# A change to a kernel

A Trainium2 kernel in Tile for eight cores. Each change is traced through the code before it is run; then its result is given, and at the end why.

## The inputs

From the reference program:

~~~python
kernel_name = 'mk_sandwich_d1_jaxref_r8_27681c'
~~~

The reference program's inputs, by name, type and shape, before any split over the cores:

~~~text
L0_attn_x: bfloat16 [16, 256, 256]
L0_attn_wq_codes: bfloat16 [256, 2048]
L0_attn_wq_scales: bfloat16 [8, 2048]
L0_attn_bq: bfloat16 [2048]
L0_attn_wk_codes: bfloat16 [256, 2048]
L0_attn_wk_scales: bfloat16 [8, 2048]
L0_attn_bk: bfloat16 [2048]
L0_attn_wv_codes: bfloat16 [256, 2048]
L0_attn_wv_scales: bfloat16 [8, 2048]
L0_attn_bv: bfloat16 [2048]
L0_attn_wo_codes: bfloat16 [2048, 256]
L0_attn_wo_scales: bfloat16 [64, 256]
L0_attn_bo: bfloat16 [256]
L0_ffn_gate_weight: bfloat16 [64, 256]
L0_ffn_Wg: bfloat16 [64, 176, 256]
L0_ffn_Wu: bfloat16 [64, 176, 256]
L0_ffn_Wd: bfloat16 [64, 256, 176]
L0_ffn_Sg: bfloat16 [352, 256]
L0_ffn_Su: bfloat16 [352, 256]
L0_ffn_Sd: bfloat16 [256, 352]
~~~

## The kernel

This version passes the check below. Parts that the changes do not touch are left out, as marked.

~~~python
import math
import concourse.bass as bass
from concourse import mybir
from concourse.masks import make_identity
FP = mybir.dt.float32
BF = mybir.dt.bfloat16
U32 = mybir.dt.uint32
I32 = mybir.dt.int32
I16 = mybir.dt.int16
ALU = mybir.AluOpType
ACT = mybir.ActivationFunctionType
AX = mybir.AxisListType
PSUM = bass.MemoryType.PSUM
DRAM = bass.MemoryType.DRAM
RG = [list(range(8))]
# ... lines 16 to 24 left out
def kernel(tc, ins, outs):
    nc = tc.nc
    out = outs[0]
    pid = nc.partition_id()
    V, S, G, T = nc.vector, nc.scalar, nc.gpsimd, nc.tensor
    dma = nc.sync.dma_start
    x = ins["L0_attn_x"]
    SCALE = 1.0 / math.sqrt(128.0)
    with (
        tc.sbuf_pool(name="per", bufs=1) as per,
        tc.tile_pool(name="wk", bufs=2) as wk,
        tc.tile_pool(name="dr", bufs=1, space=DRAM) as dr,
    ):
        pa_cm = tc.tile_pool(name="pa", bufs=1)
        pa = pa_cm.__enter__()
        ps_cm = tc.tile_pool(name="ps", bufs=2, space=PSUM)
        ps = ps_cm.__enter__()
        def psg(shape, dt=FP, name="g"):
            return ps.tile(shape, dt, tag="g", bufs=2, name=name)
        xt = per.tile([128, 4, 256], BF, name="xt")
        for i2 in range(2):
            dma(
                out=xt[:, 2 * i2 : 2 * i2 + 2, :],
                in_=x[bass.ds(pid + 8 * i2, 1)].rearrange("b (t p) d -> p (b t) d", p=128),
            )
        braw = per.tile([32, 128], BF, name="braw")
        dma(out=braw[0:16], in_=ins["L0_attn_bq"].rearrange("(h d) -> h d", d=128))
        dma(out=braw[16:32], in_=ins["L0_attn_bk"].rearrange("(h d) -> h d", d=128))
        bvb = pa.tile([128, 2048], BF, name="bvb")
        wqkv = {n: [] for n in "qkv"}
        for hg in range(4):
            cs = slice(hg * 512, hg * 512 + 512)
            for n in "qkv":
                w = pa.tile([128, 2, 512], BF, name=f"w{n}{hg}")
                sc = pa.tile([128, 2, 512], BF, tag="sc", bufs=5, name="sc")
                dma(out=w[:], in_=ins[f"L0_attn_w{n}_codes"].rearrange("(k p) f -> p k f", p=128)[:, :, cs])
                sv = ins[f"L0_attn_w{n}_scales"].rearrange("(k b) f -> b k f", b=4)[:, :, cs]
                for b in range(4):
                    dma(out=sc[32 * b : 32 * b + 32], in_=sv[b : b + 1].to_broadcast([32, 2, 512]))
                (G if n == "v" else V).tensor_tensor(w[:], w[:], sc[:], ALU.mult)
                wqkv[n].append(w)
            if hg == 0:
                dma(out=bvb[:], in_=ins["L0_attn_bv"].rearrange("(o f) -> o f", o=1).to_broadcast([128, 2048]))
        wo = per.tile([128, 16, 256], BF, name="wo")
        wosc = pa.tile([128, 16, 256], BF, name="sco")
        dma(out=wo[:], in_=ins["L0_attn_wo_codes"].rearrange("(k p) f -> p k f", p=128))
        sv = ins["L0_attn_wo_scales"].rearrange("(k b) f -> b k f", b=4)
        for b in range(4):
            dma(out=wosc[32 * b : 32 * b + 32], in_=sv[b : b + 1].to_broadcast([32, 16, 256]))
        bo = per.tile([1, 256], BF, name="bo")
        dma(out=bo[:], in_=ins["L0_attn_bo"].rearrange("(o f) -> o f", o=1))
        gwr = per.tile([64, 256], BF, name="gwr")
        dma(out=gwr[:], in_=ins["L0_ffn_gate_weight"][:, :])
        sgr = per.tile([88, 4, 256], BF, name="sgr")
        sur = per.tile([88, 4, 256], BF, name="sur")
        sdr = per.tile([128, 2, 352], BF, name="sdr")
        dma(out=sgr[:], in_=ins["L0_ffn_Sg"].rearrange("(k p) f -> p k f", p=88))
        dma(out=sur[:], in_=ins["L0_ffn_Su"].rearrange("(k p) f -> p k f", p=88))
        dma(out=sdr[:], in_=ins["L0_ffn_Sd"].rearrange("(k p) f -> p k f", p=128))
        wgr = per.tile([88, 16, 256], BF, name="wgr")
        wur = per.tile([88, 16, 256], BF, name="wur")
        wdr = per.tile([128, 16, 176], BF, name="wdr")
        dma(out=wgr[:], in_=ins["L0_ffn_Wg"].rearrange("e (k p) f -> p (e k) f", p=88))
        dma(out=wur[:], in_=ins["L0_ffn_Wu"].rearrange("e (k p) f -> p (e k) f", p=88))
        dma(out=wdr[:], in_=ins["L0_ffn_Wd"].rearrange("e (k p) f -> p (e k) f", p=128))
        mhalf = per.tile([128, 4], FP, name="mhalf")
        G.memset(mhalf[:], -0.5)
        def rstd_of(mv, n, name):
            r = wk.tile([128, n], FP, tag="rstd", name=name)
            G.tensor_scalar(r[:], mv[:, :, 1], EPS, None, ALU.add)
            G.tensor_tensor(r[:], r[:], mhalf[:, 0:n], ALU.pow)
            return r
        def stats(mv, i, src):
            st = wk.tile([128, 6], FP, tag="bst", bufs=4, name="bst")
            V.bn_stats(st[:], src)
            V.bn_aggr(mv[:, i, :], st[:])
        ident = per.tile([128, 128], BF, name="ident")
# ... lines 102 to 105 left out
        r0 = rstd_of(mv0, 4, "r0")
# ... lines 107 to 110 left out
        for k in range(2):
            pt = psg([128, 512], BF, name="xTp")
# ... lines 113 to 116 left out
        pt = psg([128, 32], BF, name="bTp")
        T.transpose(pt[:], braw[:], ident[0:32, 0:32])
        S.copy(bqk[:], pt[:])
        identf = per.tile([128, 128], FP, name="identf")
        make_identity(nc, identf[:])
        ones = per.tile([128, 128], BF, name="ones")
        G.memset(ones[:], 1.0)
        tri = per.tile([128, 128], BF, name="tri")
        G.affine_select(out=tri[:], in_=ones[:], pattern=[[1, 128]], compare_op=ALU.is_ge, fill=0.0, base=0, channel_multiplier=-1)
        onesE = per.tile([128, 63], BF, name="onesE")
        G.memset(onesE[:], 0.0)
        G.memset(onesE[:, 31:32], 1.0)
        pcol_i = per.tile([128, 1], I32, name="pcol_i")
        G.iota(pcol_i[:], pattern=[[0, 1]], base=0, channel_multiplier=1)
        pcol = per.tile([128, 1], FP, name="pcol")
        G.tensor_copy(pcol[:], pcol_i[:])
        def fiota(name, shape, pattern, base=0, dt=FP, rr=None, **kw):
            t = per.tile(shape, dt, name=name)
            G.iota(t[:] if rr is None else t[:].rearrange(rr, **kw), pattern=pattern, base=base, channel_multiplier=0, allow_small_or_imprecise_dtypes=True)
            return t
        colE = fiota("colE", [128, 128], [[0, 16], [1, 8]], rr="p (q e) -> p q e", e=8)
        colJ = fiota("colJ", [128, 128], [[1, 16], [0, 8]], rr="p (q e) -> p q e", e=8)
        row_i = per.tile([128, 2], I32, name="row_i")
        V.tensor_scalar(row_i[:, 0:1], pcol_i[:], 7, None, ALU.bitwise_and)
        V.tensor_scalar(row_i[:, 1:2], pcol_i[:], 3, None, ALU.logical_shift_right)
        row = per.tile([128, 2], FP, name="row")
        G.tensor_copy(row[:], row_i[:])
        selE = per.tile([128, 128], BF, name="selE")
        V.tensor_scalar(selE[:], colE[:], row[:, 0:1], None, ALU.is_equal)
        sel = per.tile([128, 128], BF, name="sel")
        V.scalar_tensor_tensor(sel[:], colJ[:], row[:, 1:2], selE[:], ALU.is_gt, ALU.mult)
# ... lines 148 to 156 stand in the diff
        cf = per.tile([32, 4], BF, name="cf")
# ... lines 158 to 165 stand in the diff
        for t in range(4):
            G.memset(vv[:, t, :, 128:129], 1.0)
        oT = per.tile([128, NH, 512], BF, name="oT")
        def qkv(hg):
            for j in range(4):
                h = hg * 4 + j
                for n, dst, bofs in (("q", qT, 0), ("k", kT, 16)):
                    p = psg([128, 512])
                    for k in range(2):
                        T.matmul(p[:], wqkv[n][hg][:, k, j * 128 : j * 128 + 128], xT[:, k, :], start=(k == 0), stop=(k == 1))
                    if n == "q" or j == 3:
                        S.activation(dst[:, h, :], p[:], ACT.Identity, bias=bqk[:, bofs + h : bofs + h + 1])
                    else:
                        V.tensor_scalar(dst[:, h, :], p[:], bqk[:, bofs + h : bofs + h + 1], None, ALU.add)
            for t in range(4):
                p = psg([128, 512])
                for k in range(2):
                    T.matmul(p[:], xT[:, k, t * 128 : t * 128 + 128], wqkv["v"][hg][:, k, :], start=(k == 0), stop=(k == 1))
                V.tensor_tensor(
                    vv[:, t, hg * 4 : hg * 4 + 4, 0:128], p[:].rearrange("p (h d) -> p h d", d=128),
                    bvb[:, hg * 512 : hg * 512 + 512].rearrange("p (h d) -> p h d", d=128), ALU.add,
                )
        def scores(hg, b):
            pT = pa.tile([128, 4, 2, 256], BF, tag="pT", bufs=3, name="pT")
            for jp in range(2):
                sp = ps.tile([128, 2, 2, 256], FP, tag="s", bufs=2, name="sp")
                for jj in range(2):
                    h = hg * 4 + jp * 2 + jj
# ... lines 194 to 198 left out
                S.activation(pT[:, jp * 2 : jp * 2 + 2], sp[:], ACT.Exp, scale=SCALE)
            return pT
        def av(hg, b, pT):
            ons = []
            for qt in range(2):
                op = ps.tile([128, 2, 512], FP, tag="o", bufs=1, name="op")
                for j in range(4):
                    o_ap = op[:, j // 2, (j % 2) * 129 : (j % 2) * 129 + 129]
                    for kt in range(2):
                        T.matmul(
                            o_ap, pT[:, j, kt, qt * 128 : qt * 128 + 128], vv[:, b * 2 + kt, hg * 4 + j, 0:129],
                            start=(kt == 0), stop=(kt == 1),
                        )
                ov = op[:, :, 0:258].rearrange("p a (b d) -> p a b d", d=129)
                rec = wk.tile([128, 2, 2, 1], FP, tag="rec", bufs=4, name="rec")
                V.reciprocal(rec[:], ov[:, :, :, 128:129])
                on = wk.tile([128, 4, 128], BF, tag="on", bufs=4, name="on")
                V.tensor_tensor(
                    on[:].rearrange("p (a b) d -> p a b d", b=2), ov[:, :, :, 0:128],
                    rec[:].to_broadcast([128, 2, 2, 128]), ALU.mult,
                )
                ons.append(on)
            return ons
        def otr(hg, b, ons):
            for qt in range(2):
                tp = psg([128, 4, 128], BF, name="oTp")
                for j in range(4):
                    T.transpose(tp[:, j, :], ons[qt][:, j, :], ident[:])
# ... lines 227 to 279 stand in the diff
            gk = wk.tile([128, 2, 8], FP, tag="gk", name="gk")
            for tt in range(2):
                V.max(gs[:, tt, :], gm[:, tt, :])
            V.tensor_tensor(gk[:], gm[:], gs[:, :, 2:3].to_broadcast([128, 2, 8]), ALU.is_ge)
            em = wk.tile([128, 2, 64], FP, tag="em", name="em")
            V.tensor_tensor(
                em[:].rearrange("p t (g e) -> p t g e", e=8), ex[:].rearrange("p t (g e) -> p t g e", e=8),
                gk[:].unsqueeze(3).to_broadcast([128, 2, 8, 8]), ALU.mult,
            )
# ... lines 289 to 307 stand in the diff
            pT = scores(hg, 0)
            if prev is not None:
# ... lines 310 to 329 stand in the diff
        ps_cm.__exit__(None, None, None)
# ... lines 331 to 514 stand in the diff
            mq = mall[hb][:].rearrange("p r (i e) -> p (r i) e", e=64)
            T.matmul(tq[:], onesE[:, 31 - q : 63 - q], mq[:, j, :], start=(q == 0), stop=(q == 31))
        tqs = pb.tile([32, 64], BF, name="tqs")
        V.tensor_copy(tqs[:], tq[:])
        po = psg([128, 4, 64], name="po")
# ... lines 520 to 605 stand in the diff
~~~

## The check

Each version is built for the chip and then run in the instruction-level simulator with its race detector on. The run must end, and the outputs must be finite and agree with the reference within bounds. A version can fail by a data race, a semaphore race, a deadlock, NaN or inf, wrong values, a read of memory that it has not written, or a refusal by the build. The simulator fills memory that was never written with NaN and refuses most reads of bytes that still belong to an earlier tile. Tile gives a tile its slot at its first write; tiles of one tag take their slots in the order in which the code first writes them, while other ready work may be reordered; a deadlock over slots is found when the kernel is built.

## Change 1, to the kernel above

~~~diff
--- before.py
+++ after.py
@@ -148,9 +148,16 @@
         HM = per.tile([96, 12, 8], BF, name="HM")
         colH = fiota("colH", [96, 96], [[1, 12], [0, 8]], rr="p (q e) -> p q e", e=8)
         V.tensor_scalar(HM[:].rearrange("p a b -> p (a b)"), colH[:], row[0:96, 1:2], None, ALU.is_equal)
+        selX = per.tile([96, 8, 8], BF, name="selX")
+        V.tensor_copy(selX[:], selE[0:96, 0:8].unsqueeze(1).to_broadcast([96, 8, 8]))
+        hi_pos = per.tile([96, 1], FP, name="hi_pos")
+        V.tensor_scalar(hi_pos[:], row[0:96, 1:2], 0.5, None, ALU.is_gt)
+        V.tensor_scalar(selX[:, 0, :], selX[:, 0, :], hi_pos[:], None, ALU.mult)
+        row0 = per.tile([96, 1], FP, name="row0")
+        V.tensor_scalar(row0[:], pcol[0:96], 0.5, None, ALU.is_lt)
         ioH = fiota("ioH", [128, 96], [[1, 12], [0, 8]], dt=I16, rr="p (q e) -> p q e", e=8)
         ioL = fiota("ioL", [128, 64], [[1, 8], [0, 8]], dt=I16, rr="p (q e) -> p q e", e=8)
-        jq = fiota("jq", [128, 16, 64], [[1, 16], [0, 64]], dt=BF)
+        jq = [fiota(f"jq{hb}", [128, 16, 64], [[128, 16], [0, 64]], base=128 + 2048 * hb, dt=BF) for hb in range(2)]
         gtab = fiota("gtab", [32, 8, 4], [[2, 8], [16, 2], [1, 2]], rr="p r (a b) -> p r a b", b=2)
         gown = per.tile([32, 4], FP, name="gown")
         V.tensor_copy(gown[:].rearrange("p (o f) -> p o f", o=1), gtab[:, bass.ds(pid, 1), :])
@@ -158,8 +165,14 @@
         V.tensor_scalar(cf[:], gown[:], pcol[0:32], None, ALU.is_gt)
         coef = per.tile([32, 4, 128], BF, name="coef")
         G.tensor_copy(coef[:], cf[:].unsqueeze(2).to_broadcast([32, 4, 128]))
-        ecol = fiota("ecol", [128, 64], [[1, 64]], base=1)
-        e96 = fiota("e96", [128, 64], [[96, 64]])
+        allx = dr.tile([4224, 320], BF, name="allx")
+        yd = dr.tile([4224, 256], BF, name="yd")
+        zz = per.tile([128, 320], BF, name="zz")
+        G.memset(zz[:], 0.0)
+        dma(out=allx[0:128, :], in_=zz[:])
+        dma(out=yd[:].rearrange("(a p) f -> p a f", p=128), in_=zz[:, 0:256].unsqueeze(1).to_broadcast([128, 33, 256]))
+        A2 = per.tile([8, 96], FP, name="A2")
+        G.memset(A2[:], 0.0)
         qT = pa.tile([128, NH, 512], BF, name="qT")
         kT = pa.tile([128, NH, 512], BF, name="kT")
         vv = pa.tile([128, 4, NH, 132], BF, name="vv")
@@ -227,53 +240,63 @@
                 c0 = b * 256 + qt * 128
                 S.copy(oT[:, hg * 4 : hg * 4 + 4, c0 : c0 + 128], tp[:])
         x1 = per.tile([128, 4, 256], FP, name="x1")
-        xb = per.tile([128, 4, 256], BF, name="xb")
+        xw = per.tile([128, 4, 320], BF, name="xw")
         xbT = per.tile([128, 2, 512], BF, name="xbT")
         mask = per.tile([128, 4, 64], BF, name="mask")
         wts = per.tile([128, 4, 64], FP, name="wts")
         gT = per.tile([128, 2, 64], FP, name="gT")
         mall = [per.tile([128, 8, 128], BF, name=f"mall{b}") for b in range(2)]
-        allx = dr.tile([2, 8, 2, 128, 256], BF, name="allx")
+        def gate_weights():
+            gst = wk.tile([64, 6], FP, tag="gst", name="gst")
+            V.bn_stats(gst[:], gwr[:])
+            gmv = wk.tile([64, 2], FP, tag="gmv", name="gmv")
+            V.bn_aggr(gmv[:], gst[:])
+            gwc = wk.tile([64, 256], FP, tag="gwc", bufs=1, name="gwc")
+            V.tensor_scalar(gwc[:], gwr[:], gmv[:, 0:1], None, ALU.subtract)
+            pt = psg([128, 2, 64], FP, name="gTp")
+            for k in range(2):
+                T.transpose(pt[:, k, :], gwc[:, k * 128 : k * 128 + 128], identf[0:64, 0:64])
+            S.copy(gT[:], pt[:])
         def post(b):
             t0 = 2 * b
+            ts = slice(t0, t0 + 2)
             p = psg([128, 2, 256], name="ap")
             for tt in range(2):
                 t = t0 + tt
                 for h in range(NH):
                     T.matmul(p[:, tt, :], oT[:, h, t * 128 : t * 128 + 128], wo[:, h, :], start=(h == 0), stop=False)
                 T.matmul(p[:, tt, :], ones[0:1, :], bo[:], start=False, stop=True)
+            yield
             mv = wk.tile([128, 2, 2], FP, tag="mv", name="mv")
             for tt in range(2):
                 stats(mv, tt, p[:, tt, :])
             r = rstd_of(mv, 2, "ra")
             for tt in range(2):
                 V.tensor_scalar(x1[:, t0 + tt, :], p[:, tt, :], mv[:, tt, 0:1], r[:, tt : tt + 1], ALU.subtract, ALU.mult)
-            V.tensor_add(x1[:, t0 : t0 + 2, :], x1[:, t0 : t0 + 2, :], xt[:, t0 : t0 + 2, :])
-            mv2 = wk.tile([128, 2, 2], FP, tag="mv2", name="mv2")
-            for tt in range(2):
-                stats(mv2, tt, x1[:, t0 + tt, :])
-            r2 = rstd_of(mv2, 2, "rb")
-            xf = wk.tile([128, 2, 256], FP, tag="xf", bufs=1, name="xf")
-            for tt in range(2):
-                V.tensor_scalar(xf[:, tt, :], x1[:, t0 + tt, :], mv2[:, tt, 0:1], r2[:, tt : tt + 1], ALU.subtract, ALU.mult)
-            G.tensor_copy(xb[:, t0 : t0 + 2, :], xf[:])
+            V.tensor_add(x1[:, ts, :], x1[:, ts, :], xt[:, ts, :])
             xfT = wk.tile([128, 2, 256], FP, tag="xfT", bufs=1, name="xfT")
             pt = psg([128, 2, 256], FP, name="x1Tp")
             for k in range(2):
                 for tt in range(2):
-                    T.transpose(pt[:, k, tt * 128 : tt * 128 + 128], xf[:, tt, k * 128 : k * 128 + 128], identf[:])
+                    T.transpose(pt[:, k, tt * 128 : tt * 128 + 128], x1[:, t0 + tt, k * 128 : k * 128 + 128], identf[:])
             S.copy(xfT[:], pt[:])
+            yield
+            mv2 = wk.tile([128, 2, 2], FP, tag="mv2", name="mv2")
+            for tt in range(2):
+                stats(mv2, tt, x1[:, t0 + tt, :])
+            r2 = rstd_of(mv2, 2, "rb")
             lg = psg([128, 2, 64], name="lg")
             for tt in range(2):
                 for k in range(2):
                     T.matmul(lg[:, tt, :], xfT[:, k, tt * 128 : tt * 128 + 128], gT[:, k, :], start=(k == 0), stop=(k == 1))
             nmx = wk.tile([128, 2], FP, tag="nmx", name="nmx")
             V.tensor_reduce(nmx[:], lg[:], AX.X, ALU.max, negate=True)
+            V.tensor_tensor(nmx[:], nmx[:], r2[:], ALU.mult)
+            yield
             ex = wk.tile([128, 2, 64], FP, tag="ex", name="ex")
             sm = wk.tile([128, 2], FP, tag="sm", name="sm")
             for tt in range(2):
-                S.activation(ex[:, tt, :], lg[:, tt, :], ACT.Exp, bias=nmx[:, tt : tt + 1], accum_out=sm[:, tt : tt + 1])
-            S.copy(xbT[:, :, b * 256 : b * 256 + 256], xfT[:])
+                S.activation(ex[:, tt, :], lg[:, tt, :], ACT.Exp, bias=nmx[:, tt : tt + 1], scale=r2[:, tt : tt + 1], accum_out=sm[:, tt : tt + 1])
             gm = wk.tile([128, 2, 8], FP, tag="gm", name="gm")
             V.tensor_reduce(gm[:], ex[:].rearrange("p t (g e) -> p t g e", e=8), AX.X, ALU.max)
             gs = wk.tile([128, 2, 8], FP, tag="gs", name="gs")
@@ -289,19 +312,86 @@
             es = wk.tile([128, 2, 8], FP, tag="es", name="es")
             for tt in range(2):
                 V.max(es[:, tt, :], em[:, tt, :])
-            V.tensor_tensor(mask[:, t0 : t0 + 2, :], em[:], es[:, :, 5:6].to_broadcast([128, 2, 64]), ALU.is_ge)
+            V.tensor_tensor(mask[:, ts, :], em[:], es[:, :, 5:6].to_broadcast([128, 2, 64]), ALU.is_ge)
             with tc.collective(replica_groups=RG, shared_outs=[mall[b][:]], sems=1) as cc:
                 (rsem,) = cc.sems
-                inc = cc.remote_dma_broadcast_einops(mall[b][:], mask[:, t0 : t0 + 2, :].rearrange("p t e -> p (t e)"), remote_sem=rsem, repeat="R p f -> S p R f")
+                inc = cc.remote_dma_broadcast_einops(mall[b][:], mask[:, ts, :].rearrange("p t e -> p (t e)"), remote_sem=rsem, repeat="R p f -> S p R f")
                 cc.wait_inc(rsem, inc, acquire=[mall[b][:]])
-            with tc.collective(replica_groups=RG, shared_outs=[allx[b]], sems=1) as cc:
-                (rsem,) = cc.sems
-                inc = cc.remote_dma_broadcast_einops(allx[b], xb[:, t0 : t0 + 2, :], remote_sem=rsem, repeat="R p i f -> S R i p f")
-                cc.wait_inc(rsem, inc, acquire=[allx[b]])
             rs = wk.tile([128, 2], FP, tag="rs", name="rs")
             V.reciprocal(rs[:], sm[:])
-            V.tensor_tensor(wts[:, t0 : t0 + 2, :], ex[:], mask[:, t0 : t0 + 2, :], ALU.mult)
-            V.tensor_tensor(wts[:, t0 : t0 + 2, :], wts[:, t0 : t0 + 2, :], rs[:].unsqueeze(2).to_broadcast([128, 2, 64]), ALU.mult)
+            V.tensor_tensor(wts[:, ts, :], ex[:], mask[:, ts, :], ALU.mult)
+            V.tensor_tensor(wts[:, ts, :], wts[:, ts, :], rs[:].unsqueeze(2).to_broadcast([128, 2, 64]), ALU.mult)
+            V.tensor_copy(xw[:, ts, 256:320], wts[:, ts, :])
+            for tt in range(2):
+                V.tensor_scalar(xw[:, t0 + tt, 0:256], x1[:, t0 + tt, :], mv2[:, tt, 0:1], r2[:, tt : tt + 1], ALU.subtract, ALU.mult)
+            ax = allx[128 + b * 2048 : 128 + b * 2048 + 2048, :].rearrange("(r i p) f -> r i p f", r=8, i=2)
+            with tc.collective(replica_groups=RG, shared_outs=[ax], sems=1) as cc:
+                (rsem,) = cc.sems
+                inc = cc.remote_dma_broadcast_einops(ax, xw[:, ts, :], remote_sem=rsem, repeat="R p i f -> S R i p f")
+                cc.wait_inc(rsem, inc, acquire=[ax])
+            yield
+            pt = psg([128, 2, 256], BF, name="xbTp")
+            for k in range(2):
+                for tt in range(2):
+                    T.transpose(pt[:, k, tt * 128 : tt * 128 + 128], xw[:, t0 + tt, k * 128 : k * 128 + 128], ident[:])
+            S.copy(xbT[:, :, b * 256 : b * 256 + 256], pt[:])
+            yield
+        totB = [per.tile([128, 128], BF, name=f"totB{hb}") for hb in range(2)]
+        A = [per.tile([96, 2, 12, 8], BF, name=f"A{hb}") for hb in range(2)]
+        lv = [per.tile([128, 8], FP, name=f"lv{hb}") for hb in range(2)]
+        def route(hb):
+            m8 = wk.tile([128, 16, 8], BF, name="m8", tag="m8", bufs=1)
+            V.tensor_copy(m8[:], mall[hb][:].rearrange("p r (i e) -> p (r i) e", e=64)[:, :, bass.ds(pid * 8, 8)])
+            m8f = m8[:].rearrange("p q e -> p (q e)")
+            pp = psg([128, 128], name="totp")
+            T.matmul(pp[:], m8f, ones[:], start=True, stop=True)
+            V.tensor_copy(totB[hb][:], pp[:])
+            pos = psg([128, 128], name="pos")
+            T.matmul(pos[:], tri[:], m8f, start=True, stop=False)
+            if hb == 1:
+                T.matmul(pos[:], totB[0][:], selE[:], start=False, stop=False)
+            T.matmul(pos[:], totB[hb][:], sel[:], start=False, stop=True)
+            code = wk.tile([128, 3, 128], I16, name="code", tag="code", bufs=1)
+            V.tensor_tensor(code[:, 0, :], pos[:], m8f, ALU.mult)
+            V.tensor_scalar(code[:, 1, :], code[:, 0, :], 3, None, ALU.logical_shift_right)
+            V.tensor_scalar(code[:, 2, :], code[:, 0, :], 7, None, ALU.bitwise_and)
+            yield
+            H = wk.tile([128, 16, 12, 8], BF, name="H", tag="H", bufs=1)
+            L = wk.tile([128, 16, 2, 64], BF, name="L", tag="L", bufs=1)
+            Lo = wk.tile([128, 16, 64], BF, name="Lo", tag="Lo", bufs=1)
+            V.tensor_tensor(
+                Lo[:].rearrange("p q (l e) -> p q l e", e=8),
+                code[:, 2, :].rearrange("p (q e) -> p q e", e=8).unsqueeze(2).to_broadcast([128, 16, 8, 8]),
+                ioL[:].rearrange("p (h e) -> p h e", e=8).unsqueeze(1).to_broadcast([128, 16, 8, 8]), ALU.is_equal,
+            )
+            V.tensor_tensor(
+                H[:], code[:, 1, :].rearrange("p (q e) -> p q e", e=8).unsqueeze(2).to_broadcast([128, 16, 12, 8]),
+                ioH[:].rearrange("p (h e) -> p h e", e=8).unsqueeze(1).to_broadcast([128, 16, 12, 8]), ALU.is_equal,
+            )
+            V.tensor_scalar(L[:, :, 0, :], Lo[:], pcol[:], None, ALU.mult)
+            V.tensor_tensor(L[:, :, 1, :], jq[hb][:], Lo[:], ALU.mult)
+            tk = psg([96, 2, 64], name="tk")
+            for q in range(16):
+                T.matmul(
+                    tk[:].rearrange("p a b -> p (a b)"), H[:, q].rearrange("p a b -> p (a b)"), L[:, q].rearrange("p a b -> p (a b)"),
+                    start=(q == 0), stop=(q == 15),
+                )
+            yield
+            mq = wk.tile([128, 16, 8], FP, name="mq", tag="mq", bufs=1)
+            V.tensor_tensor(mq[:], m8[:], jq[hb][:, :, 0:8], ALU.mult)
+            V.tensor_reduce(lv[hb][:], mq[:].rearrange("p q e -> p e q"), AX.X, ALU.max)
+            tkm = wk.tile([96, 2, 8, 8], FP, name="tkm", tag="tkm", bufs=1)
+            V.tensor_tensor(
+                tkm[:], tk[:].rearrange("p a (l e) -> p a l e", e=8),
+                selX[:].unsqueeze(1).to_broadcast([96, 2, 8, 8]), ALU.mult,
+            )
+            tr = wk.tile([96, 2, 8], FP, name="tr", tag="tr")
+            V.tensor_reduce(tr[:], tkm[:], AX.X, ALU.add)
+            V.tensor_tensor(
+                A[hb][:], tr[:].unsqueeze(2).to_broadcast([96, 2, 12, 8]),
+                HM[:].unsqueeze(1).to_broadcast([96, 2, 12, 8]), ALU.mult,
+            )
+            yield
         prev = None
         for hg in range(4):
             qkv(hg)
@@ -310,20 +400,19 @@
                 otr(hg - 1, 0, prev)
             prev = av(hg, 0, pT)
         V.tensor_tensor(wo[:], wo[:], wosc[:], ALU.mult)
-        pt = psg([128, 2, 64], BF, name="gTp")
-        for k in range(2):
-            T.transpose(pt[:, k, :], gwr[:, k * 128 : k * 128 + 128], ident[0:64, 0:64])
-        S.copy(gT[:], pt[:])
+        gate_weights()
         pT = scores(0, 1)
         otr(3, 0, prev)
         for hg in range(4):
             nxt = scores(hg + 1, 1) if hg < 3 else None
             prev = av(hg, 1, pT)
             if hg == 0:
-                post(0)
+                p0 = post(0)
+            if hg < 3:
+                for _ in range((2, 1, 2)[hg]):
+                    next(p0)
             otr(hg, 1, prev)
             pT = nxt
-        post(1)
         pa_cm.__exit__(None, None, None)
         pb_cm = tc.tile_pool(name="pb", bufs=1, reuse_waits="tile")
         pb = pb_cm.__enter__()
@@ -331,184 +420,140 @@
         ps_cm = tc.tile_pool(name="ps2", bufs=8, space=PSUM, reuse_waits="tile")
         ps = ps_cm.__enter__()
         def psg(shape, dt=FP, name="g"):
-            return ps.tile(shape, dt, tag="g", bufs=8, name=name)
+            return ps.tile(shape, dt, tag="g", bufs=6, name=name)
         wgT = pb.tile([128, 8, 2, 176], BF, name="wgT")
         wuT = pb.tile([128, 8, 2, 176], BF, name="wuT")
         wdT = pb.tile([88, 8, 2, 256], BF, name="wdT")
         sgT = pb.tile([128, 2, 352], BF, name="sgT")
         suT = pb.tile([128, 2, 352], BF, name="suT")
         sdT = pb.tile([88, 4, 256], BF, name="sdT")
-        for e in range(0, 8, 2):
-            for raw, dst in ((wgr, wgT), (wur, wuT)):
-                pt = psg([128, 2, 2, 176], BF, name="wTp")
-                for ee in range(2):
-                    for k in range(2):
-                        for m in range(2):
-                            T.transpose(pt[:, ee, k, m * 88 : m * 88 + 88], raw[:, (e + ee) * 2 + m, k * 128 : k * 128 + 128], ident[0:88, 0:88])
-                S.copy(dst[:, e : e + 2], pt[:])
+        def fill_gu(raw, dst, e):
+            pt = psg([128, 2, 2, 176], BF, name="wTp")
+            for ee in range(2):
+                for k in range(2):
+                    for m in range(2):
+                        T.transpose(pt[:, ee, k, m * 88 : m * 88 + 88], raw[:, (e + ee) * 2 + m, k * 128 : k * 128 + 128], ident[0:88, 0:88])
+            S.copy(dst[:, e : e + 2], pt[:])
+        def fill_d(e):
             pt = psg([88, 2, 2, 256], BF, name="wdTp")
             for ee in range(2):
                 for m in range(2):
                     for k in range(2):
                         T.transpose(pt[:, ee, m, k * 128 : k * 128 + 128], wdr[:, (e + ee) * 2 + k, m * 88 : m * 88 + 88], ident[:])
             S.copy(wdT[:, e : e + 2], pt[:])
-        for raw, dst in ((sgr, sgT), (sur, suT)):
+        def fill_s(raw, dst):
             pt = psg([128, 2, 352], BF, name="sTp")
             for k in range(2):
                 for m in range(4):
                     T.transpose(pt[:, k, m * 88 : m * 88 + 88], raw[:, m, k * 128 : k * 128 + 128], ident[0:88, 0:88])
             S.copy(dst[:], pt[:])
-        pt = psg([88, 4, 256], BF, name="sdTp")
-        for m in range(4):
-            for k in range(2):
-                T.transpose(pt[:, m, k * 128 : k * 128 + 128], sdr[:, k, m * 88 : m * 88 + 88], ident[:])
-        S.copy(sdT[:], pt[:])
-        totB = [None, None]
-        tk = psg([96, 2, 64], name="tk")
-        pos_s = []
-        m8s = []
-        def route(hb):
-            m8 = pb.tile([128, 16, 8], BF, name=f"m8{hb}")
-            V.tensor_copy(m8[:], mall[hb][:].rearrange("p r (i e) -> p (r i) e", e=64)[:, :, bass.ds(pid * 8, 8)])
-            m8f = m8[:].rearrange("p q e -> p (q e)")
-            m8s.append(m8f)
-            pp = psg([128, 128], name="totp")
-            T.matmul(pp[:], m8f, ones[:], start=True, stop=True)
-            totB[hb] = pb.tile([128, 128], BF, name=f"totB{hb}")
-            V.tensor_copy(totB[hb][:], pp[:])
-            pos = psg([128, 128], name="pos")
-            T.matmul(pos[:], tri[:], m8f, start=True, stop=False)
-            if hb == 1:
-                T.matmul(pos[:], totB[0][:], selE[:], start=False, stop=False)
-            T.matmul(pos[:], totB[hb][:], sel[:], start=False, stop=True)
-            p1 = pb.tile([128, 128], FP, name=f"p1{hb}")
-            V.tensor_copy(p1[:], pos[:])
-            pos_s.append(p1)
-            sl = pb.tile([128, 128], FP, name=f"sl{hb}")
-            V.scalar_tensor_tensor(sl[:], p1[:], 95.5, p1[:], ALU.is_lt, ALU.mult)
-            V.tensor_tensor(sl[:], sl[:], m8f, ALU.mult)
-            return sl
-        def onehots(hb, sl):
-            si = pb.tile([128, 128], I16, name=f"si{hb}")
-            V.tensor_scalar(si[:], sl[:], -1.0, None, ALU.add)
-            hi = pb.tile([128, 128], I16, name=f"hi{hb}")
-            lo = pb.tile([128, 128], I16, name=f"lo{hb}")
-            V.tensor_scalar(hi[:], si[:], 3, None, ALU.logical_shift_right)
-            V.tensor_scalar(lo[:], si[:], 7, None, ALU.bitwise_and)
-            H = pb.tile([128, 16, 12, 8], BF, name=f"H{hb}")
-            L = pb.tile([128, 16, 2, 64], BF, name=f"L{hb}")
-            Lo = pb.tile([128, 16, 64], BF, name=f"Lo{hb}")
-            V.tensor_tensor(
-                H[:], hi[:].rearrange("p (q e) -> p q e", e=8).unsqueeze(2).to_broadcast([128, 16, 12, 8]),
-                ioH[:].rearrange("p (h e) -> p h e", e=8).unsqueeze(1).to_broadcast([128, 16, 12, 8]), ALU.is_equal,
-            )
-            V.tensor_tensor(
-                Lo[:].rearrange("p q (l e) -> p q l e", e=8),
-                lo[:].rearrange("p (q e) -> p q e", e=8).unsqueeze(2).to_broadcast([128, 16, 8, 8]),
-                ioL[:].rearrange("p (h e) -> p h e", e=8).unsqueeze(1).to_broadcast([128, 16, 8, 8]), ALU.is_equal,
-            )
-            V.tensor_scalar(L[:, :, 0, :], Lo[:], pcol[:], None, ALU.mult)
-            V.scalar_tensor_tensor(L[:, :, 1, :], jq[:], float(16 * hb), Lo[:], ALU.add, ALU.mult)
-            for q in range(16):
-                T.matmul(
-                    tk[:].rearrange("p a b -> p (a b)"), H[:, q].rearrange("p a b -> p (a b)"), L[:, q].rearrange("p a b -> p (a b)"),
-                    start=(hb == 0 and q == 0), stop=(hb == 1 and q == 15),
-                )
-        sl0 = route(0)
-        onehots(0, sl0)
-        sl1 = route(1)
-        nE = psg([128, 8], name="nEp")
-        T.matmul(nE[:], totB[0][:], selE[:, 0:8], start=True, stop=False)
-        T.matmul(nE[:], totB[1][:], selE[:, 0:8], start=False, stop=True)
-        nEs = pb.tile([128, 8], FP, name="nEs")
-        V.tensor_copy(nEs[:], nE[:])
-        for hb, sl in ((0, sl0), (1, sl1)):
-            lst = pb.tile([128, 128], FP, name=f"lst{hb}")
-            V.tensor_tensor(
-                lst[:].rearrange("p (q e) -> p q e", e=8), pos_s[hb][:].rearrange("p (q e) -> p q e", e=8),
-                nEs[:].unsqueeze(1).to_broadcast([128, 16, 8]), ALU.is_equal,
-            )
-            big = pb.tile([128, 128], FP, name=f"big{hb}")
-            V.tensor_scalar(big[:], pos_s[hb][:], 95.5, 96.0, ALU.is_gt, ALU.mult)
-            V.tensor_tensor(big[:], big[:], m8s[hb], ALU.mult)
-            if hb == 1:
-                V.tensor_tensor(lst[:], lst[:], big[:], ALU.mult)
-                V.tensor_add(sl[:], sl[:], lst[:])
-            else:
-                lm = pb.tile([128, 128], FP, name="lm0")
-                V.tensor_tensor(lm[:], lst[:], big[:], ALU.mult)
-        lmb = pb.tile([128, 16, 8], BF, name="lmb")
-        V.tensor_scalar(lmb[:].rearrange("p q e -> p (q e)"), lm[:], 1.0 / 96.0, None, ALU.mult)
-        onehots(1, sl1)
-        lvp = pb.tile([128, 2, 8], FP, name="lvp")
-        V.tensor_reduce(lvp[:, 0, :], lmb[:].rearrange("p q e -> p e q"), AX.X, ALU.add)
-        lmq = pb.tile([128, 16, 8], FP, name="lmq")
-        V.tensor_tensor(lmq[:], lmb[:], jq[:, :, 0:8], ALU.mult)
-        V.tensor_reduce(lvp[:, 1, :], lmq[:].rearrange("p q e -> p e q"), AX.X, ALU.add)
-        lvb = pb.tile([128, 2, 8], BF, name="lvb")
-        V.tensor_scalar(lvb[:, 0, :], lvp[:, 0, :], pcol[:], None, ALU.mult)
-        V.tensor_copy(lvb[:, 1, :], lvp[:, 1, :])
-        lp = psg([8, 2], name="lp")
-        for a in range(2):
-            T.matmul(lp[:, a : a + 1], lvb[:, a, :], ones[:, 0:1], start=True, stop=True)
-        tkm = pb.tile([96, 2, 8, 8], FP, name="tkm")
-        V.tensor_tensor(
-            tkm[:], tk[:].rearrange("p a (l e) -> p a l e", e=8),
-            selE[0:96, 0:8].unsqueeze(1).unsqueeze(1).to_broadcast([96, 2, 8, 8]), ALU.mult,
-        )
-        tr = pb.tile([96, 2, 8], FP, name="tr")
-        V.tensor_reduce(tr[:], tkm[:], AX.X, ALU.add)
-        lps = pb.tile([8, 2], FP, name="lps")
-        V.tensor_copy(lps[:], lp[:])
-        A = pb.tile([96, 2, 12, 8], BF, name="A")
-        V.tensor_tensor(
-            A[:], tr[:].unsqueeze(2).to_broadcast([96, 2, 12, 8]),
-            HM[:].unsqueeze(1).to_broadcast([96, 2, 12, 8]), ALU.mult,
-        )
-        A2 = pb.tile([8, 2, 96], BF, name="A2")
-        G.memset(A2[:], 0.0)
-        V.tensor_copy(A2[:, :, 95:96], lps[:].unsqueeze(2))
+        def fill_sd():
+            pt = psg([88, 4, 256], BF, name="sdTp")
+            for m in range(4):
+                for k in range(2):
+                    T.transpose(pt[:, m, k * 128 : k * 128 + 128], sdr[:, k, m * 88 : m * 88 + 88], ident[:])
+            S.copy(sdT[:], pt[:])
+        hs = pb.tile([88, 4, 512], BF, name="hs")
+        def fill_shared(m):
+            gp = psg([88, 512], name="sgp")
+            up = psg([88, 512], name="sup")
+            for dst, w in ((gp, sgT), (up, suT)):
+                for k in range(2):
+                    T.matmul(dst[:], w[:, k, m * 88 : m * 88 + 88], xbT[:, k, :], start=(k == 0), stop=(k == 1))
+            sg = pb.tile([88, 512], FP, tag="ssg", name="ssg", bufs=2)
+            S.activation(sg[:], gp[:], ACT.Silu)
+            V.tensor_tensor(hs[:, m, :], sg[:], up[:], ALU.mult)
+        fills = [lambda e=e, r=r, d=d: fill_gu(r, d, e) for e in range(0, 8, 2) for r, d in ((wgr, wgT), (wur, wuT))]
+        fills += [lambda: fill_s(sgr, sgT), lambda: fill_s(sur, suT)]
+        fills += [lambda e=e: fill_d(e) for e in range(0, 8, 2)] + [fill_sd]
+        def fill(n):
+            for _ in range(n):
+                if fills:
+                    fills.pop(0)()
+        p1 = post(1)
+        next(p1)
+        fill(4)
+        next(p1)
+        fill(2)
+        next(p1)
+        fill(2)
+        r0 = route(0)
+        next(r0)
+        next(r0)
+        next(r0)
+        next(p1)
+        fill(3)
+        r1 = route(1)
+        next(r1)
+        fill(2)
+        next(r1)
+        next(r1)
+        nE = psg([8, 1], name="nEp")
+        T.matmul(nE[:], selE[:, 0:8], totB[0][:, 0:1], start=True, stop=False)
+        T.matmul(nE[:], selE[:, 0:8], totB[1][:, 0:1], start=False, stop=True)
+        V.tensor_max(lv[0][:], lv[0][:], lv[1][:])
+        V.tensor_scalar(lv[0][:], lv[0][:], pcol[:], None, ALU.add)
+        lvT = psg([8, 128], name="lvT")
+        T.transpose(lvT[:], lv[0][:], identf[:])
+        lm = pb.tile([8, 1], FP, name="lm")
+        V.tensor_reduce(lm[:], lvT[:], AX.X, ALU.max)
+        V.scalar_tensor_tensor(A2[:, 0:1], nE[:], 95.5, lm[:], ALU.is_gt, ALU.mult)
         ixp = psg([96, 2, 8], name="ixp")
-        for a in range(2):
-            T.matmul(ixp[:, a, :], A[:, a].rearrange("p a b -> p (a b)"), selE[0:96, 0:8], start=True, stop=False)
-            T.matmul(ixp[:, a, :], A2[:, a, :], selE[0:8, 0:8], start=False, stop=True)
-        ixs = pb.tile([96, 8], FP, name="ixs")
-        V.tensor_copy(ixs[:], ixp[:, 0, :])
-        idx = pb.tile([96, 8], U32, name="idx")
-        V.scalar_tensor_tensor(idx[:], ixp[:, 1, :], 128.0, ixs[:], ALU.mult, ALU.add)
-        rows = allx[:].rearrange("b r i p f -> (b r i p) f")
-        allo = dr.tile([2, 8, 4, 96, 256], BF, name="allo")
+        for g in range(2):
+            for hb in range(2):
+                for a in range(2):
+                    T.matmul(ixp[:, g, :], A[hb][:, a].rearrange("p a b -> p (a b)"), selE[0:96, 0:8], start=(hb == 0 and a == 0), stop=(g == 0 and hb == 1 and a == 1))
+        T.matmul(ixp[:, 1, :], A2[:], identf[0:8, 0:8], start=False, stop=True)
+        e1 = pb.tile([96, 16], FP, name="e1")
+        ixf = ixp[:].rearrange("p a b -> p (a b)")
+        V.scalar_tensor_tensor(e1[:], ixf, 0.5, pcol[0:96].to_broadcast([96, 16]), ALU.is_lt, ALU.mult)
+        idx = pb.tile([96, 2, 8], U32, name="idx")
+        V.tensor_tensor(idx[:].rearrange("p a b -> p (a b)"), ixf, e1[:], ALU.add)
+        lt = pb.tile([64, 256], BF, name="lt")
         gts = []
         for e in range(8):
-            gt = pb.tile([96, 256], BF, tag="gt", bufs=8, name="gt")
-            G.indirect_dma_start(out=gt[:], out_offset=None, in_=rows, in_offset=bass.IndirectOffsetOnAxis(ap=idx[:, e : e + 1], axis=0), bounds_check=4095, oob_is_err=False)
+            gt = pb.tile([96, 320], BF, tag="gt", bufs=8, name="gt")
+            G.indirect_dma_start(out=gt[:], out_offset=None, in_=allx[:], in_offset=bass.IndirectOffsetOnAxis(ap=idx[:, 1, e : e + 1], axis=0), bounds_check=4223, oob_is_err=False)
             gts.append(gt)
-        obs = [pb.tile([96, 4, 256], BF, name=f"ob{c}") for c in range(2)]
+        next(p1)
+        fill(20)
+        fill_shared(0)
+        fill_shared(1)
+        fill_shared(2)
+        fill_shared(3)
+        ob = pb.tile([96, 8, 256], BF, name="ob")
+        wt8 = pb.tile([96, 8], FP, name="wt8")
+        def down(e, ac):
+            dp = psg([96, 256], name="dp")
+            for m in range(2):
+                T.matmul(dp[:], ac[:, m, :], wdT[:, e, m, :], start=(m == 0), stop=(m == 1))
+            S.activation(ob[:, e, :], dp[:], ACT.Copy, scale=wt8[:, e : e + 1])
+            G.indirect_dma_start(out=yd[:], out_offset=bass.IndirectOffsetOnAxis(ap=idx[:, 0, e : e + 1], axis=0), in_=ob[:, e, :], in_offset=None, bounds_check=4223, compute_op=ALU.add)
+        pend = None
         for e in range(8):
             pt = psg([128, 2, 96], BF, name="geT")
             for k in range(2):
                 T.transpose(pt[:, k, :], gts[e][:, k * 128 : k * 128 + 128], ident[0:96, 0:96])
             xeT = pb.tile([128, 2, 96], BF, tag="xeT", bufs=4, name="xeT")
             V.tensor_copy(xeT[:], pt[:])
+            V.tensor_scalar(wt8[:, e : e + 1], gts[e][:, 256:320].rearrange("p (g j) -> p g j", j=8)[:, bass.ds(pid, 1), e], row0[:], None, ALU.max)
             gu = psg([88, 2, 2, 96], name="gu")
             for a, w in ((0, wgT), (1, wuT)):
                 for m in range(2):
                     for k in range(2):
                         T.matmul(gu[:, a, m, :], w[:, e, k, m * 88 : m * 88 + 88], xeT[:, k, :], start=(k == 0), stop=(k == 1))
+            if pend is not None:
+                down(e - 1, pend)
             sg = pb.tile([88, 2, 96], FP, tag="sg", bufs=4, name="sg")
             S.activation(sg[:], gu[:, 0], ACT.Silu)
             ac = pb.tile([88, 2, 96], BF, tag="ac", bufs=4, name="ac")
             V.tensor_tensor(ac[:], sg[:], gu[:, 1], ALU.mult)
-            dp = psg([96, 256], name="dp")
-            for m in range(2):
-                T.matmul(dp[:], ac[:, m, :], wdT[:, e, m, :], start=(m == 0), stop=(m == 1))
-            S.copy(obs[e // 4][:, e % 4, :], dp[:])
-            if e % 4 == 3:
-                c = e // 4
-                with tc.collective(replica_groups=RG, shared_outs=[allo[c]], sems=1) as cc:
-                    (rsem,) = cc.sems
-                    inc = cc.remote_dma_broadcast_einops(allo[c], obs[c][:], remote_sem=rsem, repeat="R p e f -> S R e p f")
-                    cc.wait_inc(rsem, inc, acquire=[allo[c]])
+            pend = ac
+        down(7, pend)
+        with tc.collective(replica_groups=RG, shared_outs=[lt[:]], sems=1) as cc:
+            (rsem,) = cc.sems
+            inc = cc.remote_dma_broadcast_einops(lt[:], ob[0:1, :, :], remote_sem=rsem, repeat="R p e f -> S (R e) (p f)")
+            cc.wait_inc(rsem, inc, acquire=[lt[:]])
         tq = psg([32, 64], name="tq")
         for q in range(32):
             hb, j = q // 16, q % 16
@@ -520,86 +565,50 @@
         for t in range(4):
             T.matmul(po[:, t, :], coef[:, t, :], tqs[:], start=True, stop=False)
             T.matmul(po[:, t, :], tri[:], mask[:, t, :], start=False, stop=True)
-        ovr = pb.tile([128, 4, 64], FP, name="ovr")
-        V.tensor_scalar(ovr[:], po[:], 95.5, None, ALU.is_gt)
-        val = pb.tile([128, 4, 64], FP, name="val")
-        V.tensor_scalar(val[:], po[:], 95.5, None, ALU.is_lt)
-        V.tensor_tensor(val[:], val[:], mask[:], ALU.mult)
         wov = pb.tile([128, 4, 64], BF, name="wov")
-        V.tensor_tensor(wov[:], wts[:], ovr[:], ALU.mult)
-        key = pb.tile([128, 4, 64], FP, name="key")
-        erow = pb.tile([128, 64], FP, name="erow")
-        G.iota(erow[:].rearrange("p (r c e) -> p r c e", r=8, c=2), pattern=[[384, 8], [3072, 2], [96, 4]], base=0, channel_multiplier=0, allow_small_or_imprecise_dtypes=True)
-        epos = pb.tile([128, 64], FP, name="epos")
-        G.iota(epos[:].rearrange("p (r c e) -> p r c e", r=8, c=2), pattern=[[4, 8], [32, 2], [1, 4]], base=1, channel_multiplier=0, allow_small_or_imprecise_dtypes=True)
-        V.tensor_tensor(key[:], po[:], erow[:].unsqueeze(1).to_broadcast([128, 4, 64]), ALU.add)
-        V.tensor_tensor(key[:], key[:], val[:], ALU.mult)
-        kw = pb.tile([128, 4, 64], FP, name="kw")
-        V.scalar_tensor_tensor(kw[:].rearrange("p t e -> p (t e)"), wts[:].rearrange("p t e -> p (t e)"), 0.49, val[:].rearrange("p t e -> p (t e)"), ALU.mult, ALU.mult)
-        ev = pb.tile([128, 4, 64], FP, name="ev")
-        V.tensor_tensor(ev[:], val[:], epos[:].unsqueeze(1).to_broadcast([128, 4, 64]), ALU.mult)
-        V.tensor_add(kw[:], kw[:], ev[:])
-        k8 = pb.tile([128, 4, 8], FP, name="k8")
-        w8 = pb.tile([128, 4, 8], FP, name="w8")
-        for t in range(4):
-            V.max(k8[:, t, :], key[:, t, :])
-            V.max(w8[:, t, :], kw[:, t, :])
-        ix = pb.tile([128, 4, 8], I32, name="ix")
-        V.tensor_scalar(ix[:], k8[:], -1.0, None, ALU.add)
-        wi = pb.tile([128, 4, 8], I32, name="wi")
-        V.tensor_copy(wi[:], w8[:])
-        wf = pb.tile([128, 4, 8], FP, name="wf")
-        V.tensor_copy(wf[:], wi[:])
-        V.tensor_sub(w8[:], w8[:], wf[:])
-        V.tensor_scalar(w8[:], w8[:], 1.0 / 0.49, None, ALU.mult)
+        V.scalar_tensor_tensor(wov[:].rearrange("p t e -> p (t e)"), po[:].rearrange("p t e -> p (t e)"), 95.5, wts[:].rearrange("p t e -> p (t e)"), ALU.is_gt, ALU.mult)
         woT = pb.tile([64, 512], BF, name="woT")
         pt = psg([64, 512], BF, name="woTp")
         for t in range(4):
             T.transpose(pt[:, t * 128 : t * 128 + 128], wov[:, t, :], ident[:])
         V.tensor_copy(woT[:], pt[:])
-        hs = pb.tile([88, 4, 512], BF, name="hs")
-        for m in range(4):
-            gp = psg([88, 512], name="sgp")
-            up = psg([88, 512], name="sup")
-            for dst, w in ((gp, sgT), (up, suT)):
-                for k in range(2):
-                    T.matmul(dst[:], w[:, k, m * 88 : m * 88 + 88], xbT[:, k, :], start=(k == 0), stop=(k == 1))
-            sg = pb.tile([88, 512], FP, tag="ssg", name="ssg", bufs=2)
-            S.activation(sg[:], gp[:], ACT.Silu)
-            V.tensor_tensor(hs[:, m, :], sg[:], up[:], ALU.mult)
-        lt = pb.tile([64, 256], BF, name="lt")
-        for c in range(2):
-            for r in range(8):
-                dma(out=lt[r * 8 + c * 4 : r * 8 + c * 4 + 4, :], in_=allo[c, r, :, 95, :])
-        orows = allo[:].rearrange("c r e s f -> (c r e s) f")
+        yps = []
+        for i2 in range(2):
+            yp = ps.tile([128, 2, 256], FP, tag="y", bufs=2, name="yp")
+            yps.append(yp)
+            for tt in range(2):
+                t = 2 * i2 + tt
+                for m in range(4):
+                    T.matmul(yp[:, tt, :], hs[:, m, t * 128 : t * 128 + 128], sdT[:, m, :], start=(m == 0), stop=False)
+        ya = [pb.tile([128, 8, 2, 256], BF, name=f"ya{i2}") for i2 in range(2)]
+        for i2 in range(2):
+            ysrc = yd[128 + i2 * 2048 : 128 + i2 * 2048 + 2048, :].rearrange("(s i p) f -> s i p f", s=8, i=2)
+            with tc.collective(replica_groups=RG, shared_outs=[ya[i2][:]], sems=1) as cc:
+                (rsem,) = cc.sems
+                inc = cc.remote_dma_broadcast_einops(ya[i2][:], ysrc, remote_sem=rsem, rearrange="R S i p f -> S p R i f")
+                cc.wait_inc(rsem, inc, acquire=[ya[i2][:]])
         res = pb.tile([128, 4, 256], BF, name="res")
         allr = pb.tile([128, 8, 4, 256], BF, name="allr")
-        for t in range(4):
-            yp = psg([128, 256], name="yp")
-            for m in range(4):
-                T.matmul(yp[:], hs[:, m, t * 128 : t * 128 + 128], sdT[:, m, :], start=(m == 0), stop=False)
-            T.matmul(yp[:], woT[:, t * 128 : t * 128 + 128], lt[:], start=False, stop=False)
-            for k in range(6):
-                gk = pb.tile([128, 256], BF, name=f"gk{t}_{k}")
-                V.memset(gk[:], 0.0)
-                G.indirect_dma_start(out=gk[:], out_offset=None, in_=orows, in_offset=bass.IndirectOffsetOnAxis(ap=ix[:, t, k : k + 1].bitcast(U32), axis=0), bounds_check=6143, oob_is_err=False)
-                dg = pb.tile([128, 128], BF, tag="dg", bufs=4, name="dg")
-                V.tensor_scalar(dg[:], ident[:], w8[:, t, k : k + 1], None, ALU.mult)
-                T.matmul(yp[:], dg[:], gk[:], start=False, stop=(k == 5))
-            mv = wk.tile([128, 1, 2], FP, tag="mv", name="mvy")
-            stats(mv, 0, yp[:])
-            r = rstd_of(mv, 1, "ry")
-            yn = pb.tile([128, 256], FP, tag="yn", name="yn", bufs=2)
-            V.tensor_scalar(yn[:], yp[:], mv[:, 0, 0:1], r[:], ALU.subtract, ALU.mult)
-            V.tensor_add(res[:, t, :], yn[:], x1[:, t, :])
-            if t % 2 == 1:
-                i2 = t // 2
-                ar = allr[:, :, 2 * i2 : 2 * i2 + 2, :]
-                with tc.collective(replica_groups=RG, shared_outs=[allr[:]], sems=1) as cc:
-                    (rsem,) = cc.sems
-                    inc = cc.remote_dma_broadcast_einops(ar, res[:, 2 * i2 : 2 * i2 + 2, :], remote_sem=rsem, repeat="R p i f -> S p R i f")
-                    cc.wait_inc(rsem, inc, acquire=[allr[:]])
-                for hf in range(2):
-                    dma(out=out[8 * i2 : 8 * i2 + 8, hf * 128 : hf * 128 + 128, :].rearrange("r p d -> p r d"), in_=allr[:, :, 2 * i2 + hf, :])
+        for i2 in range(2):
+            yp = yps[i2]
+            mv = wk.tile([128, 2, 2], FP, tag="mv", name="mvy")
+            for tt in range(2):
+                t = 2 * i2 + tt
+                T.matmul(yp[:, tt, :], woT[:, t * 128 : t * 128 + 128], lt[:], start=False, stop=False)
+                for rr in range(8):
+                    T.matmul(yp[:, tt, :], ident[:], ya[i2][:, rr, tt, :], start=False, stop=(rr == 7))
+                stats(mv, tt, yp[:, tt, :])
+            r = rstd_of(mv, 2, "ry")
+            yn = pb.tile([128, 2, 256], FP, tag="yn", name="yn", bufs=2)
+            for tt in range(2):
+                V.tensor_scalar(yn[:, tt, :], yp[:, tt, :], mv[:, tt, 0:1], r[:, tt : tt + 1], ALU.subtract, ALU.mult)
+            V.tensor_add(res[:, 2 * i2 : 2 * i2 + 2, :], yn[:], x1[:, 2 * i2 : 2 * i2 + 2, :])
+            ar = allr[:, :, 2 * i2 : 2 * i2 + 2, :]
+            with tc.collective(replica_groups=RG, shared_outs=[allr[:]], sems=1) as cc:
+                (rsem,) = cc.sems
+                inc = cc.remote_dma_broadcast_einops(ar, res[:, 2 * i2 : 2 * i2 + 2, :], remote_sem=rsem, repeat="R p i f -> S p R i f")
+                cc.wait_inc(rsem, inc, acquire=[allr[:]])
+            for hf in range(2):
+                dma(out=out[8 * i2 : 8 * i2 + 8, hf * 128 : hf * 128 + 128, :].rearrange("r p d -> p r d"), in_=allr[:, :, 2 * i2 + hf, :])
         ps_cm.__exit__(None, None, None)
         pb_cm.__exit__(None, None, None)
~~~

### Trace

1. The diff in order.
 - Constants: `selX`, `hi_pos`, `row0`, and `jq` split into two bf16 iotas with bases 128 and 2176. DRAM `allx` and `yd` (4224 rows), `zz`, and `A2` as fp32 [8,96].
 - `xw` (320 wide) replaces `xb`, and `gate_weights` centres the gate.
 - `post` becomes a generator with five yields.
 - `route` moves ahead of the main loop, with `wk` tags `m8`, `code`, `H`, `L`, `Lo`, `mq`, `tkm`, `tr`.
 - The main loop steps `post(0)` by 2, 1, 2.
 - Pool `ps2`: tag `g` drops from 8 to 6 bufs. The fills become functions interleaved with `post(1)` and the routes.
 - The index build makes `ixp` with two column groups. Gathers read 320 columns, and `down` scatter-adds to `yd`.
 - One collective fills `lt`, two fill `ya`. `yp` becomes `[128, 2, 256]` on tag `y` with 2 bufs, opened before `ya` and finished later.

2. Generator counts. `post` yields after `ap`, after `xfT`, after `nmx`, after the `ax` collective and after `xbT`. `post(0)` gets 2+1+2 = 5 calls. `next(p1)` appears three times before route 0, once after it and once after the gathers, also 5. `route` yields three times and each route is called three times. No call runs past its last yield.

3. Can `lg` of `post(0)` deadlock on tag `g` with 2 slots? At hg=1 it stays live across `otr(1, 1)`, which needs two `oTp` tiles. The second can take the slot that the first frees after its `S.copy`, or the one that the `Exp` that reads `lg` frees. That `Exp` needs only `lg`, `nmx` and `r2`, none of which comes from `oTp`, so it can be scheduled ahead. In `ps2`, `lg`, two fills, `totp`, `pos` and `tk` make exactly six. No cycle is formed.

4. Gate algebra. Each row of `gwc` sums to zero, so x1·gwc equals (x1−mean)·gw. `scale=r2` and `nmx*r2` restore the normalised logits, with r2 positive. This holds.

5. Routing by hand. `code = pos*m8` is 1..n for chosen tokens and 0 for the rest. Code 1 gives hi 0, lo 1; code 95 gives hi 11, lo 7; code 96 gives hi 12, outside the 12 columns. The zeros pile up in cell (0,0), which `selX[:, 0, :] * hi_pos` removes. Row bases run 128, 256, ..., 4096, multiples of 128 up to 32×128, exact in bf16; p up to 127 is exact too. The largest row is 4096+127 = 4223, equal to `bounds_check`.

6. Slot 0 takes the last overflow token: `lm` is the largest row, gated by `nE > 95.5`. `ixp` group 0 omits it, so its scatter goes to row 0. Empty slot p goes to row p below 128, which was zeroed. Are scatter indices unique within one DMA? Real rows are at least 128 and distinct, and empties are distinct, so yes. Successive scatters all name `yd[:]`, so Tile orders them as overlapping writes.

7. `ixp` in one bank: group 0 ends (hb=1, a=1) before group 1 starts. Group 1's start clears bits of a finished group whose data stay. The later fp32 `A2` matmul adds only to group 1's columns, whose bits group 1 set. Closed.

8. First writes: `allx[0:128]` by `zz`, the rest by the two collectives; `yd` by the zero DMA; `wt8` column e before `down(e)`, which runs one iteration later; `hs` by `fill_shared` 0..3 after `xbT`. `ob` row 0 is written for all eight experts before the `lt` broadcast. All sources exist.

9. Space while `pa` is open. `pa` sums to 4096+24576+10240+8192+16384+16384+16896+12288 = 109056 bytes. The visible `per` is about 82144 and `wk` 21888, giving 213088 plus unseen tiles, against roughly 208 KiB = 212992. The 11392 bytes of route tags in `wk` are first written only after `pa_cm.__exit__`. Whether the builder reserves them during `pa` is not stated, and the limit itself is given as approximate. A build refusal is possible but undecided.

10. Final accumulation. `yp = ps.tile([128, 2, 256], FP, tag="y"...)` is 2×256×4 = 2048 bytes, exactly one bank. For i2=0: tt=0 runs m=0..3 with `start=(m == 0), stop=False`, leaving columns 0..255 holding the shared expert's sum for t=0, the group still open. Then tt=1, m=0 issues `start=True` into columns 256..511 of the same bank. The Trainium skill's PSUM page states that a first matmul clears written-bits over the whole 2 KiB bank in the quadrants it writes, here all four. So the bits of columns 0..255 become clear and the data stay.

11. Does anything set those bits again before the next add? tt=1, m=1..3 write only columns 256..511. The next write to columns 0..255 is `T.matmul(yp[:, tt, :], woT[...], lt[:], start=False, stop=False)` with tt=0. The same page says a matmul without the flag overwrites where the bit is clear. The shared sum of t=0 is therefore replaced by the overflow term, and the eight `ya` matmuls add onto that. For tt=1 the bits are still set, so t=1 is right. For i2=1, t=2 loses its shared part the same way.

12. Can another order save it? Matmuls run in issue order on TensorE. Moving tt=1's start ahead of tt=0's start would rescue tt=0 but clear tt=1 if tt=1 had already written, and both sit before `lt` and `ya`, which depend on the experts. In written order the loss is certain. The older code gave each t its own tile, and `post`'s `ap` closes tt=0, bias included, before tt=1 starts, so `ap` is sound.

13. By that page the effect on a chip is finite: stats and `rstd_of` normalise a sum without the shared expert, so `res` for t=0 and t=2 would be wrong on every core, half of the tokens. The forecast ranks this first as certain in written order; the space total of step 9 remains a lesser possibility. Wrong values are expected.

Verdict before the run: it gives wrong values (chance of passing: 6 in 100).

### Result

The version was refused by the build.

~~~text
ValueError: Not enough space for pool "pa" with 106.5 kb per partition, max_allocated=0 in MemoryType.SB. There was 102.09375 kb per partition left
Pool allocated at kernel.py:46
~~~

## Trying a fix

Step 9 found this: `pa` wants 106.5 kb, 102.09375 kb is left, so 4512 bytes are missing. The route tags in `wk` are reserved; `H` and `L` hold 7168 and belong in `pb`. Steps 10 and 11 give a second fault, the extra start in `yp`, mended too.

~~~diff
--- before.py
+++ after.py
@@ -357,6 +357,6 @@
             V.tensor_scalar(code[:, 2, :], code[:, 0, :], 7, None, ALU.bitwise_and)
             yield
-            H = wk.tile([128, 16, 12, 8], BF, name="H", tag="H", bufs=1)
-            L = wk.tile([128, 16, 2, 64], BF, name="L", tag="L", bufs=1)
+            H = pb.tile([128, 16, 12, 8], BF, name="H", tag="H", bufs=1)
+            L = pb.tile([128, 16, 2, 64], BF, name="L", tag="L", bufs=1)
             Lo = wk.tile([128, 16, 64], BF, name="Lo", tag="Lo", bufs=1)
             V.tensor_tensor(
@@ -580,5 +580,5 @@
                 t = 2 * i2 + tt
                 for m in range(4):
-                    T.matmul(yp[:, tt, :], hs[:, m, t * 128 : t * 128 + 128], sdT[:, m, :], start=(m == 0), stop=False)
+                    T.matmul(yp[:, tt, :], hs[:, m, t * 128 : t * 128 + 128], sdT[:, m, :], start=(tt == 0 and m == 0), stop=False)
         ya = [pb.tile([128, 8, 2, 256], BF, name=f"ya{i2}") for i2 in range(2)]
         for i2 in range(2):
~~~

`pa` gains 7168 bytes against 4512 missing, leaving 2656 spare. `route` runs only after `pb` opens; `pb` then holds about 96500 bytes of some 111700. In each `yp` bank only the first matmul clears bits, so tt=1 overwrites its clear columns and tt=0 keeps its sum. The risks are a fault that the refusal hid: a slot deadlock, a race around `yd`, or bf16 rounding beyond the bounds. Chance of passing: 77 in 100.

The patched version stopped with an error in the simulator.

~~~text
concourse.bass_interp.WorkerFailure: Worker process crashed during simulation: 1 (exit code 1), 2 (exit code 1), 3 (exit code 1), 4 (exit code 1), 5 (exit code 1), 6 (exit code 1), 7 (exit code 1)
Worker 1 raised RuntimeError: I-1864: start=False matmul into yp_1821 outside an open accumulation group in that PSUM bank (none started, already stopped, or the data belongs to another group): missing start=True?
(The other workers' errors are in this exception's `raised`, and on stderr.)
~~~

### A second try, on top of the first

The first try cured the refusal: the build passes and the run reaches `yp`. Its second edit fell short. Worker 1 stops at I-1864, a start=False matmul into `yp_1821` outside an open group in that bank. The message does not say which matmul. One candidate fits the patched lines: the tt=1 `woT` matmul, issued after tt=0's last `ident` matmul has stopped at rr=7. It comes from two sums kept open in one 2048-byte bank, whose shared parts the change wrote ahead of `lt` and `ya`. The repair has to run each sum from start to stop before the other begins, as `ap` does. Moving the four shared matmuls into the final loop supplies that without more banks, which tags `g` (6) and `y` (2) already fill.

~~~diff
--- before.py
+++ after.py
@@ -577,8 +577,4 @@
             yp = ps.tile([128, 2, 256], FP, tag="y", bufs=2, name="yp")
             yps.append(yp)
-            for tt in range(2):
-                t = 2 * i2 + tt
-                for m in range(4):
-                    T.matmul(yp[:, tt, :], hs[:, m, t * 128 : t * 128 + 128], sdT[:, m, :], start=(tt == 0 and m == 0), stop=False)
         ya = [pb.tile([128, 8, 2, 256], BF, name=f"ya{i2}") for i2 in range(2)]
         for i2 in range(2):
@@ -595,4 +591,6 @@
             for tt in range(2):
                 t = 2 * i2 + tt
+                for m in range(4):
+                    T.matmul(yp[:, tt, :], hs[:, m, t * 128 : t * 128 + 128], sdT[:, m, :], start=(m == 0), stop=False)
                 T.matmul(yp[:, tt, :], woT[:, t * 128 : t * 128 + 128], lt[:], start=False, stop=False)
                 for rr in range(8):
~~~

Each half of `yp` now takes 4 shared, 1 `woT` and 8 `ident` matmuls, one start and one stop, before the other half starts. The start at tt=1 clears bits of a finished sum and leaves its data, so both halves are right. No space or bank count changes. What remains is a fault after I-1864: a race around `yd` and `ya`, or values outside the bounds. Chance of passing: 86 in 100.

The patched version passed the check.

The runs confirm that moving `H` and `L` ends the refusal and that the final order passes; nothing was run on a chip. The move alone and the original `start=(m == 0)` order were never run, so that loss of values rests on the rule. The patch cures both faults, but the shared matmuls are no longer written ahead of `lt` and `ya`. "The repair has to run each sum from start to stop" fits this patch, not every repair: by the PSUM page, the first try's single start per bank gives right sums on the chip, since the second sum overwrites columns whose bits are clear. Only the simulator's rule on groups stopped it. Moving `L` and `Lo`, 6144 bytes, would also cover the shortage.

## Why change 1 failed

Every tag of a pool that is still open counts at the opening of the next pool, whenever its first write comes: the build's refusal bears this out, and so does its end once two of the tags left `wk`. Before the change the route scratch lay in `pb`, which opens after `pa_cm.__exit__`, so `pa` never had to fit beside it. These tags take 11392 bytes. The change also adds 4608 bytes to `per` and takes a net 896 from the other tags of `wk`, so the space left for `pa` falls by 15104 bytes in all.

The second rule is the Trainium skill's, on its PSUM page: a start clears the bits of the whole bank in the quadrants that it writes, so two sums that share a bank and a quadrant may not both start while both are open. Each `t` had its own `yp` tile before. Here the simulator also asks that a matmul without start fall inside an open group of its bank.

On a chip. The build refuses this version, so no program exists and nothing reaches a chip.

The trace in hindsight. Step 9 had the cause and let it go: "Whether the builder reserves them during `pa` is not stated". Its own sum already counted these tags and, at 213088, was over its limit of about 208 KiB before any unseen tile. `xT`, whose tile line is left out but which is read as `xT[:, k, :]` over 512 columns for two `k`, likely needs 2048 more.

Step 13 then ranked wrong values above a refusal, though a refusal comes before any run.

The fault of steps 10 to 12 follows from the PSUM page, but no run had the original starts. Step 12 weighed only a reordering of the two starts. It passed over the order that the patched version uses, in which each half of `yp` runs from start to stop before the other begins.

To carry over. When a change moves scratch tiles into a pool that stays open around another pool, add the full size of every tag to the sum at the inner pool's opening, whenever they are first written. If that sum already exceeds the limit before unseen tiles, forecast a refusal by the build ahead of any fault that needs a run.
